# A change to a kernel

A Trainium2 kernel in raw Bass. Each change is traced through the code before it is run; then its result is given, and at the end why.

## The inputs

From the reference program:

~~~python
kernel_name = 'mk_adaln_ffn_d1_seqx_r4_c95fc1'
~~~

The reference program's inputs, by name, type and shape:

~~~text
x: float32 [32, 64, 1024]
itok_B_8_3872: int32 [32]
L0_cond_log_dt: float32 [64]
L0_cond_C: float32 [64, 64, 2]
L0_cond_log_A_real: float32 [64, 64]
L0_cond_A_imag: float32 [64, 64]
L0_cond_D: float32 [64]
L0_ffn_gate_qweight: int32 [128, 2752]
L0_ffn_gate_scales: float16 [8, 2752]
L0_ffn_gate_zeros: int32 [8, 344]
L0_ffn_up_qweight: int32 [128, 2752]
L0_ffn_up_scales: float16 [8, 2752]
L0_ffn_up_zeros: int32 [8, 344]
L0_ffn_down_qweight: int32 [344, 1024]
L0_ffn_down_scales: float16 [22, 1024]
L0_ffn_down_zeros: int32 [22, 128]
~~~

## The kernel

This version passes the check below. Parts that the changes do not touch are left out, as marked.

~~~python
from contextlib import ExitStack
import numpy as np
import concourse.bass as bass
from concourse import mybir
F32 = mybir.dt.float32
F32R = mybir.dt.float32r
F16 = mybir.dt.float16
BF16 = mybir.dt.bfloat16
I32 = mybir.dt.int32
U16 = mybir.dt.uint16
ALU = mybir.AluOpType
ACT = mybir.ActivationFunctionType
P = 128
B, H, L = 32, 64, 1024
NS = 64
HID, INTER, PACK, GROUP = 1024, 2752, 8, 128
# ... lines 17 to 23 stand in the diff
HALF = TOK // 2
HALF_G = NG // 2
KPAD = L + P
# ... lines 27 to 39 left out
MAGIC = float(1.5 * 2 ** 23)
TWO_PI = 2 * np.pi
PI1 = 6.28125
PI2 = float(np.float32(int((TWO_PI - PI1) * 2 ** 21) / 2 ** 21))
PI3 = float(np.float32(TWO_PI - PI1 - PI2))
# ... lines 45 to 47 left out
PI_BELOW = float(np.nextafter(np.float32(np.pi), np.float32(0)))
C_B, C_A, C_LCOL = 0, 32, 64
C_OFF, C_OFF_T, C_NHPI = 72, 73, 76
C_N = 80
def const_table():
    t = np.zeros((P, C_N), np.float32)
    t[:, C_B:C_B + 32] = np.arange(32)[::-1]
    t[:, C_A:C_A + 32] = 32 * np.arange(32)[::-1]
    t[:, C_LCOL:C_LCOL + KT] = P * np.arange(KT)[None, :] + np.arange(P)[::-1, None]
    real = np.arange(P) < NS
    t[:, C_OFF] = np.where(real, np.pi / 2, 0)
    t[:, C_OFF_T] = np.where(real, 0.25, 0)
    t[:, C_NHPI] = -np.pi / 2
    return t
# ... lines 62 to 67 stand in the diff
    def __init__(self, sem):
        self.sem, self.n = sem, 0
    def inc(self, ins):
        ins.then_inc(self.sem, 1)
        self.n += 1
    def value(self):
        return self.n
# ... lines 75 to 104 left out
def build_program(nc, x, itok, log_dt, C, log_A, A_imag, D, gq, gs, gz, uq, us, uz, dq, ds, dz,
# ... lines 106 to 110 left out
    with ExitStack() as ctx:
        def sb(name, shape, dt=F32):
            return ctx.enter_context(nc.sbuf_tensor(name, shape, dt))
        def sem(name):
            return ctx.enter_context(nc.semaphore(name))
        pair = [ctx.enter_context(nc.psum_tensor(f"pair{i}", [P, 2, 512], F32)) for i in range(4)]
        bank = [pair[i // 2][:, i % 2, :] for i in range(8)]
# ... lines 118 to 124 left out
        shifts = sb("shifts", [P, 2], I32)
        ident16 = sb("ident16", [P, P], F16)
        ident = sb("ident", [P, P])
        warm = sb("warm", [P, 1])
        with ExitStack() as over:
            def sbo(name, shape, dt=F32):
                return over.enter_context(nc.sbuf_tensor(name, shape, dt))
            u_all = sbo("u_all", [P, NG, KT, P])
            toep = sbo("toep", [P, TRING, L])
            size, theta, turns, arg = (sbo(n, [P, 16, 64]) for n in ("size", "theta", "turns", "arg"))
            right, left = theta[:, :, 0:32], theta[:, :, 32:64]
            cosine = turns[:, :, 0:32]
            k_sb = sbo("k_sb", [32, 16, 32])
            par = sbo("par", [P, 4, H])
            zero = sbo("zero", [H, P])
            with ExitStack() as early:
                def sbe(name, shape, dt=F32):
                    return early.enter_context(nc.sbuf_tensor(name, shape, dt))
                logs = sbe("logs", [H, 1 + NS])
                exps = sbe("exps", [H, 1 + NS])
                power = sbe("power", [H, 1 + NS])
                power_i = sbe("power_i", [H, 1 + NS], I32)
                rest = sbe("rest", [H, 1 + NS])
# ... lines 148 to 156 stand in the diff
            s_turn = sbo("s_turn", [P, 3, ROWS])
            s_rows = sbo("s_rows", [P, 3, 2, P], F16)
            s_full = sbo("s_full", [P, 3, 2, P])
# ... lines 160 to 163 left out
            tab = sbo("tab", [P, C_N])
# ... lines 165 to 184 left out
        ai_loaded, c_loaded, d_loaded = sem("ai_loaded"), sem("c_loaded"), sem("d_loaded")
        tab_in, ident_in_sb, lens_in = sem("tab_in"), sem("ident_in_sb"), sem("lens_in")
        x_loaded = [sem(f"x_loaded{i}") for i in range(NG)]
        logs_in, u_all_ready = sem("logs_in"), sem("u_all_ready")
# ... lines 189 to 195 stand in the diff
        u_turned, conv_mm, y_ready = sem("u_turned"), sem("conv_mm"), sem("y_ready")
        x1_cast, x1_split = sem("x1_cast"), sem("x1_split")
        rows_clear, rows_in, s_ready, s_turned = sem("rows_clear"), sem("rows_in"), sem("s_ready"), sem("s_turned")
# ... lines 199 to 205 stand in the diff
        q_loaded = [sem(f"q_loaded{i}") for i in range(QRING)]
        q_shifted, centered = sem("q_shifted"), sem("centered")
        gate_mm, gate_scaled, up_mm, up_scaled = sem("gate_mm"), sem("gate_scaled"), sem("up_mm"), sem("up_scaled")
        first_up_scaled = sem("first_up_scaled")
        narrow_first = sem("narrow_first")
        mid_done, midh_done, midl_done = sem("mid_done"), sem("midh_done"), sem("midl_done")
        down_mm, down_taken = sem("down_mm"), sem("down_taken")
        high_staged, high_stored, low_ready = sem("high_staged"), sem("high_stored"), sem("low_ready")
        high_in = [sem(f"high_in{i}") for i in range(KT)]
        o16_done = sem("o16_done")
        x_fin_in = [sem(f"x_fin_in{i}") for i in range(8)]
        last_mid, last_high, last_low = sem("last_mid"), sem("last_high"), sem("last_low")
        last_mm, last_taken = sem("last_mm"), sem("last_taken")
        last_scaled, last_summed = sem("last_scaled"), sem("last_summed")
        sum_mm, sum_copied = sem("sum_mm"), sem("sum_copied")
        last_turned, last_added = sem("last_turned"), sem("last_added")
        out_ready, out_stored = sem("out_ready"), [sem(f"out_stored{i}") for i in range(4)]
# ... lines 223 to 239 left out
        def x_rows(g):
            return bass.AP(x.tensor, g * (HG * L), [[H * L, B], [L, HG], [1, L]])
        def x_in(g):
            return u_all[:, g].rearrange("p c r -> p (c r)")
        def x_slot(hf, tt):
            if hf == 1 and tt >= 4:
                return q_in[tt - 4][:].rearrange("p g n -> p (g n)").bitcast(F32)
            return x_fin[:, tt % 4, :]
# ... lines 248 to 266 stand in the diff
                h0, n = CHUNKS[c]
                sp.wait_ge(k_sb_ready, c + 1)
                dst = bass.AP(kpad.tensor, h0 * KPAD, [[32, 32], [KPAD, n], [1, 32]])
                sp.dma_start(dst, k_sb[:, 0:n, :]).then_inc(k_stored, 16)
                sp.wait_ge(k_stored, 16 * (c + 1))
            def load_toeplitz(g):
                for hh in range(HG):
                    slot = HG * (g % 2) + hh
                    if g >= 2:
                        sp.wait_ge(conv_mm, (g - 2) * HG + hh + 1)
                    src = bass.AP(kpad.tensor, (g * HG + hh) * KPAD, [[1, P], [1, L]])
                    sp.dma_start(toep[:, slot, :], src).then_inc(t_loaded[slot], 16)
            def load_rows():
                sp.wait_ge(rows_clear, 2)
                for m, s in ((0, gs), (1, us)):
                    sp.dma_start(s_rows[:, m, 0, :],
                                 bass.AP(s.tensor, 0, [[P, 16], [INTER, G], [1, P]])).then_inc(rows_in, 16)
                    sp.dma_start(s_rows[0:5 * G, m, 1, :],
                                 bass.AP(s.tensor, 16 * P, [[P, 5], [INTER, G], [1, P]])).then_inc(rows_in, 16)
                    sp.dma_start(s_rows[5 * G:6 * G, 0, 1, M_TAIL * m:M_TAIL * m + M_TAIL],
                                 bass.AP(s.tensor, TAIL * P, [[INTER, G], [1, M_TAIL]])).then_inc(rows_in, 16)
                sp.dma_start(s_rows[:, 2, 0, :], bass.AP(ds.tensor, 0, [[P, P], [1, P]])).then_inc(rows_in, 16)
                sp.dma_start(s_rows[0:ROWS - P, 2, 1, :],
                             bass.AP(ds.tensor, P * P, [[P, ROWS - P], [1, P]])).then_inc(rows_in, 16)
                zw, row = P // PACK, INTER // PACK
                for m, z in ((0, gz), (1, uz)):
                    sp.dma_start(z_rows[:, m, 0, :],
                                 bass.AP(z.tensor, 0, [[zw, 16], [row, G], [1, zw]])).then_inc(rows_in, 16)
                    sp.dma_start(z_rows[0:5 * G, m, 1, :],
                                 bass.AP(z.tensor, 16 * zw, [[zw, 5], [row, G], [1, zw]])).then_inc(rows_in, 16)
                    sp.dma_start(z_rows[5 * G:6 * G, 0, 1, zw // 2 * m:zw // 2 * m + zw // 2],
                                 bass.AP(z.tensor, TAIL * zw, [[row, G], [1, zw // 2]])).then_inc(rows_in, 16)
# ... lines 299 to 310 stand in the diff
                    sp.dma_start(rows_back[e * TAIL:e * TAIL + TAIL, 15 - r],
                                 bass.AP(q.tensor, r * INTER, [[P, TAIL], [16 * INTER, G], [1, P]])
                                 ).then_inc(rows_back_in, 16)
                    sp.dma_start(rows_back[2 * TAIL, 15 - r, :, M_TAIL * e:M_TAIL * e + M_TAIL],
                                 bass.AP(q.tensor, r * INTER + P * TAIL, [[16 * INTER, G], [1, M_TAIL]])
                                 ).then_inc(rows_back_in, 16)
            def load_weights(m, tau):
# ... lines 318 to 333 left out
                else:
                    tile_at = 2 * TAIL if t == TAIL else "gu".index(m) * TAIL + t
                    sp.dma_start(q_in[slot][:].rearrange("p g n -> p (g n)"),
                                 bass.AP(rows_back.tensor, tile_at * 16 * G * P, [[G * P, 16], [0, PACK], [1, G * P]])
                                 ).then_inc(q_loaded[slot], 16)
                sp.dma_start(z_in[slot][:].rearrange("p g n -> p (g n)"),
                             bass.AP(zscr.tensor, ("gud".index(m) * ROWS + G * t) * P, [[0, P], [1, G * P]])
                             ).then_inc(q_loaded[slot], 16)
# ... lines 342 to 347 stand in the diff
                    sp.wait_ge(k_mm, NCH)
                    sp.wait_ge(x1_split, HALF_G)
# ... lines 350 to 362 left out
            def load_x(hf, tt):
                sp.dma_start(x_slot(hf, tt), x_rows(hf * HALF_G + tt)).then_inc(x_fin_in[tt if hf else tt % 4], 16)
# ... lines 365 to 415 left out
        def _(pool):
            pool.memset(d_row[:], 0.0).then_inc(d_clear, 1)
            pool.memset(zero[:], 0.0).then_inc(const_ready, 1)
            pool.memset(s_rows[:], 1.0).then_inc(rows_clear, 1)
# ... lines 420 to 425 stand in the diff
                pool.tensor_tensor(low_1[:, :, here], y_nat[:, g % 2], high[:, :, here].bitcast(F32), ALU.subtract
                                   ).then_inc(x1_split, 1)
            def split_mid(tau):
# ... lines 429 to 436 left out
                pool.tensor_tensor(low, whole, mid_h[0:n, tau % 2].bitcast(F32), ALU.subtract).then_inc(midl_done, 1)
                if is_tail(tau):
                    pool.wait_ge(midl_done, tau + 1)
            def split_second(kt):
                if kt:
                    pool.wait_ge(high_stored, 16 * kt)
                else:
                    pool.wait_ge(y_ready, 2 * NG)
# ... lines 445 to 463 left out
            for tb in range(2):
                here = slice(512 * tb, 512 * tb + 512)
                pool.wait_ge(last_high, tb + 1)
                pool.tensor_tensor(mid_h[M_TAIL:P, LAST % 2, here], sil[0:M_TAIL, tb],
                                   mid_h[0:M_TAIL, LAST % 2, here].bitcast(F32), ALU.subtract).then_inc(last_low, 1)
                pool.wait_ge(last_low, tb + 1)
            for e in BY_POOL:
                tb, hid = divmod(e, NH)
                here = slice(512 * tb, 512 * tb + 512)
                pool.wait_ge(last_scaled, pool_before(e) + 1)
                pool.wait_ge(down_taken, down_at(LAST - 1, hid) + 1)
# ... lines 475 to 534 stand in the diff
                for tb in range(2):
                    act.wait_ge(gate_mm, 2 * (G * tau + g) + tb + 1)
# ... lines 537 to 585 left out
        def _(dve):
            step = Count(dve_step)
            def do(*steps):
                for ins in steps:
                    step.inc(ins)
                dve.wait_ge(dve_step, step.value())
            def col(i):
                return tab[:, i:i + 1]
            dve.wait_ge(logs_in, 32)
            def times(out_, a_, b_):
                return dve.tensor_tensor(out_, a_, b_, ALU.mult)
            def fma(out_, a_, c, b_):
                return dve.scalar_tensor_tensor(out=out_, in0=a_, scalar=c, in1=b_, op0=ALU.mult, op1=ALU.add)
            def series(p, r):
                yield dve.tensor_scalar(p, r, 1 / 5040.0, None, ALU.mult)
                for c in (1 / 720.0, 1 / 120.0, 1 / 24.0, 1 / 6.0, 0.5, 1.0):
                    yield dve.scalar_tensor_tensor(out=p, in0=p, scalar=c, in1=r, op0=ALU.add, op1=ALU.mult)
            do(dve.tensor_scalar(logs[:], logs[:], -87.0, 88.0, ALU.max, ALU.min))
            do(dve.tensor_scalar(power[:], logs[:], 1 / LN2, None, ALU.mult))
            do(dve.tensor_scalar(power[:], power[:], MAGIC, MAGIC, ALU.add, ALU.subtract))
            do(fma(rest[:], power[:], -LN2_1, logs[:]), dve.tensor_scalar(power_i[:], power[:], 127.0, None, ALU.add))
            do(fma(rest[:], power[:], -LN2_2, rest[:]),
               dve.tensor_scalar(power_i[:], power_i[:], 23, None, ALU.logical_shift_left))
            for ins in series(exps[:], rest[:]):
                do(ins)
# ... lines 611 to 678 stand in the diff
                do(fma(a, tu, -PI2, a))
                do(fma(a, tu, -PI3, a))
# ... lines 681 to 697 stand in the diff
                if c > 0:
                    dve.wait_ge(k_stored, c * 16)
                do(dve.tensor_copy(k_sb[:, 0:n], k_ps[0:32, 0:32 * n].rearrange("p (h b) -> p h b", h=n)))
                d_piece = bass.AP(d_row[:].tensor, h0, [[H, 32], [1, n], [1, 1]])
                dve.tensor_tensor(k_sb[:, 0:n, 31:32], k_sb[:, 0:n, 31:32], d_piece, ALU.add).then_inc(k_sb_ready, 1)
            def take_conv(g):
                if 2 <= g < HALF_G:
                    dve.wait_ge(x1_split, g - 1)
                for k in range(2):
                    here = 0 if g < HALF_G else P * (g - HALF_G)
                    rows = y_nat[:, g % 2] if g < HALF_G else y2[:]
                    dve.wait_ge(conv_mm, g * HG + 2 * k + 2)
                    dve.tensor_tensor(
# ... lines 711 to 713 left out
                        ALU.mult).then_inc(y_ready, 1)
            def unpack_rows():
# ... lines 716 to 718 left out
                for a in range(4):
                    ins = dve.tensor_scalar(raw.rearrange("p (w a) -> p w a", a=4)[:, :, a], words, 4 * a, 15,
# ... lines 721 to 726 left out
                dve.tensor_tensor(s_full[:, 0:2], s_rows[:, 0:2], s_none[:], ALU.add).then_inc(s_ready, 1)
# ... lines 728 to 783 left out
            def take_down(tau, hid):
                hf, t = divmod(tau, NT)
                at = down_at(tau, hid)
# ... lines 787 to 793 left out
                else:
                    dve.wait_ge(down_taken, down_at(tau - 1, hid) + 1)
                    dve.scalar_tensor_tensor(out=acc[:, hid, :], in0=ps, scalar=scale, in1=acc[:, hid, :],
                                             op0=ALU.mult, op1=ALU.add).then_inc(down_taken, 1)
            def multiply_last(tb):
                n0, r0 = P - M_TAIL, G * TAIL + G - 1
                dve.wait_ge(gate_scaled, 2 * G * TILES - 1 + tb)
                dve.scalar_tensor_tensor(out=sil[0:M_TAIL, tb], in0=gate_ps[n0:P, tb], scalar=ratio[n0:P, 0, r0:r0 + 1],
                                         in1=sil[n0:P, tb], op0=ALU.mult, op1=ALU.mult).then_inc(last_mid, 1)
            def take_last(e):
                tb, hid = divmod(e, NH)
                here = slice(512 * tb, 512 * tb + 512)
                dve.wait_ge(last_mm, e + 1)
                dve.wait_ge(down_taken, down_at(LAST - 1, hid) + 1)
                dve.scalar_tensor_tensor(out=o16[:, hid, here], in0=last_ps(e),
                                         scalar=s_down[:, NH * TAIL + hid:NH * TAIL + hid + 1], in1=acc[:, hid, here],
                                         op0=ALU.mult, op1=ALU.add).then_inc(last_taken, 1)
            def finish_last(tt):
# ... lines 812 to 814 left out
                dve.tensor_tensor(to, last_turn_ps(tt), to, ALU.add).then_inc(last_added, 1)
            def finish(j):
                at = turn_at(j)
                dve.wait_ge(down_mm, at + 1)
                for i in range(2):
                    tt = 2 * j + i
                    dve.wait_ge(x_fin_in[tt % 4], 16 * (tt // 4 + 1))
                    to = x_slot(0, tt)
# ... lines 823 to 840 stand in the diff
                    take_kernel(chunk_begun_at(g - 2))
                take_conv(g)
# ... lines 843 to 849 stand in the diff
                    unpack_rows()
                if g == 7:
                    take_scales()
                if g == 13:
                    dve.wait_ge(shifts_in, 16)
# ... lines 855 to 857 left out
            for tau in range(TILES):
                for g in range(G):
# ... lines 860 to 875 left out
                    if tau == 0:
                        if g < G - 1:
                            scale_first_up(g)
                        if g < 6:
                            m, at = (("d", 0), ("g", 1), ("u", 1))[g // 2]
# ... lines 881 to 911 left out
                finish_last(tt)
        @block.tensor
# ... lines 914 to 943 stand in the diff
                g, half_ = hc * 4 + q, q % 2
                for hh in range(HG):
                    if g < 2 and hh == 1:
                        multiply_kernel(1 + g)
                    if hh == 3 and chunk_begun_at(g - 2) is not None:
                        multiply_kernel(chunk_begun_at(g - 2))
                    n = HG * g + hh
# ... lines 951 to 957 stand in the diff
                    for d in range(KT):
                        mm = pe.matmul(
                            conv_ps[half_][k][:, base + B * d:base + 256],
                            toep[:, slot, P * (KT - 1 - d):P * (KT - d)],
                            u_all[:, g, 0:KT - d, B * hh:B * hh + B],
                            start=(d == 0), stop=(d == KT - 1))
                    mm.then_inc(conv_mm, 1)
            def turn_scales():
                pe.wait_ge(s_ready, 2)
                pe.wait_ge(u_all_ready, 2 * NG)
                for m in range(3):
                    to = s_ps[m // 2][:, 256 * (m % 2):256 * (m % 2) + ROWS]
                    pe.transpose(to[:, 0:P], s_full[:, m, 0, :], ident[:])
# ... lines 971 to 983 stand in the diff
                hf, t = divmod(tau, NT)
                if g == 0:
# ... lines 986 to 992 left out
                for tb in range(2):
# ... lines 994 to 997 left out
                    for part, rows in enumerate(parts_of(tau)):
                        mm = pe.matmul(gate_ps[:, tb, :], w["g"][tau % 2][:, g, :],
                                       rows[:, g, 512 * tb:512 * tb + 512],
                                       start=g == 0 and part == 0, stop=part == 1, skip_group_check=g > 0)
                    mm.then_inc(gate_mm, 1)
            def up(tau, g):
                if g == 0:
# ... lines 1005 to 1007 left out
                    if tau == 0:
                        pe.wait_ge(y_ready, 2 * NG - 2)
                for tb in range(2):
# ... lines 1011 to 1016 left out
                    for part, rows in enumerate(parts_of(tau)):
                        mm = pe.matmul(up_ps(tau)[:, tb, :], w["u"][full_before(tau) % 2][:, g, :],
# ... lines 1019 to 1021 left out
            def down(tau, hid):
                at = down_at(tau, hid)
# ... lines 1024 to 1033 left out
                for tb in range(2):
                    for part, mid in enumerate(parts):
                        mm = pe.matmul(unit_ps(tau, hid)[:, tb, :], w["d"][tau % 2][:, P * hid:P * hid + P],
# ... lines 1037 to 1065 left out
            def rows_second(tt):
                taken_before(NH)
                for hid in range(NH):
                    mm = pe.matmul(sum_ps(tt)[:, hid // 4, P * (hid % 4):P * (hid % 4) + P],
# ... lines 1070 to 1072 left out
            def turn_last(tt):
                taken_before(2 * NH)
                for hid in range(NH):
                    mm = pe.transpose(last_turn_ps(tt)[:, P * hid:P * hid + P], o16[:, hid, P * tt:P * tt + P], ident16[:])
                mm.then_inc(last_turned, 1)
            def turn_out(j):
                at = turn_at(j)
# ... lines 1080 to 1083 left out
                for i in range(2):
                    to = down_ps[at % 2][:, i, :].bitcast(F16)
                    for hid in range(NH):
                        mm = pe.transpose(to[:, P * hid:P * hid + P],
# ... lines 1088 to 1147 left out
~~~

## The check

Each version is built for the chip and then run in the instruction-level simulator with its race detector on. The run must end, and the outputs must be finite and agree with the reference within bounds. A version can fail by a data race, a semaphore race, a deadlock, NaN or inf, wrong values, a read of memory that it has not written, or a refusal by the build. The simulator fills memory that was never written with NaN and refuses most reads of bytes that still belong to an earlier tile.

## Change 1, to the kernel above

~~~diff
--- before.py
+++ after.py
@@ -17,7 +17,7 @@
 KT = L // P
 HG = 4
 NG = H // HG
-HC = 8
+HEAD_TURNS = 12
 CHUNKS = ((0, 4), (4, 4), (8, 8), (16, 8), (24, 8), (32, 8), (40, 8), (48, 8), (56, 8))
 NCH = len(CHUNKS)
 TOK = B * H
@@ -62,6 +62,8 @@
 def shift_table():
     p = np.arange(P)
     return (4 * np.stack([(P - 1 - p) % PACK, p % PACK], 1)).astype(np.int32)
+def place_of(c):
+    return (0, 4, 8)[c] if c < 3 else 8 * ((c + 1) % 2), CHUNKS[c][1]
 def chunk_begun_at(g):
     return next((c for c, (h0, n) in enumerate(CHUNKS) if c >= 3 and h0 // HG - 4 == g), None)
 class Count:
@@ -148,9 +150,12 @@
                 c_in = sbe("c_in", [H, NS, 2])
                 ai_in = sbe("ai_in", [H, NS])
                 dt, eA = exps[:, 0:1], exps[:, 1:1 + NS]
-                (are, are_arg, aim, exp_are, half_aim, arg_s, arg_c, sn, cs, em1, t1, t2, t3, zr, zi, inv) = (
-                    sbe(n, [H, NS]) for n in ("are", "are_arg", "aim", "exp_are", "half_aim", "arg_s", "arg_c", "sn",
-                                              "cs", "em1", "t1", "t2", "t3", "zr", "zi", "inv"))
+                (are, aim, exp_are, half_aim, arg_s, arg_c, sn, cs, t1, t2, t3, zr, p1, p2, p3, p4, inv) = (
+                    sbe(n, [H, NS]) for n in ("are", "aim", "exp_are", "half_aim", "arg_s", "arg_c", "sn", "cs", "t1",
+                                              "t2", "t3", "zr", "p1", "p2", "p3", "p4", "inv"))
+                norm, em1, near, far, near_0, c_re, c_im, w_re, w_im, v1, v2 = (
+                    sbe(n, [H, NS]) for n in ("norm", "em1", "near", "far", "near_0", "c_re", "c_im", "w_re", "w_im",
+                                              "v1", "v2"))
             y_nat = sbo("y_nat", [P, 2, KT, P])
             with ExitStack() as once:
                 par_h = once.enter_context(nc.sbuf_tensor("par_h", [H, 4, 2, NS], F32))
@@ -189,7 +194,11 @@
         t_loaded = [sem(f"t_loaded{i}") for i in range(TRING)]
         k_stored, zero_stored, const_ready = sem("k_stored"), sem("zero_stored"), sem("const_ready")
         dve_step = sem("dve_step")
-        f_args, f_done = sem("f_args"), sem("f_done")
+        pool_step = sem("pool_step")
+        are_ready, aim_ready, first_args, first_done = sem("are_ready"), sem("aim_ready"), sem("first_args"), sem("first_done")
+        norm_ready, inv_ready, w_ready, em_ready = sem("norm_ready"), sem("inv_ready"), sem("w_ready"), sem("em_ready")
+        sizes_ready, sizes_done = sem("sizes_ready"), sem("sizes_done")
+        angles_ready, angles_done = sem("angles_ready"), sem("angles_done")
         par_ready, par_turned = sem("par_ready"), sem("par_turned")
         lr_ready, k_mm, k_sb_ready = sem("lr_ready"), sem("k_mm"), sem("k_sb_ready")
         d_clear, rows_back_in = sem("d_clear"), sem("rows_back_in")
@@ -199,7 +208,9 @@
         scales_ready = sem("scales_ready")
         z_ready, z_stored, shifts_in, ident16_ready = (
             sem("z_ready"), sem("z_stored"), sem("shifts_in"), sem("ident16_ready"))
-        turn_ps = bank[0:2]
+        turn_ps = bank[0:2] + bank[4:6]
+        def turned_in(g, k):
+            return turn_ps[(2 * g + k) % 4 if g < HEAD_TURNS else k]
         conv_ps = [bank[2:4], bank[4:6]]
         k_ps, par_ps = bank[6], bank[7]
         s_ps = bank[0:2]
@@ -248,19 +259,16 @@
         block = ctx.enter_context(nc.Block())
         @block.sync
         def _(sp):
-            sp.dma_start(logs[:, 0:1], log_dt.rearrange("(h o) -> h o", o=1)).then_inc(logs_in, 16)
             sp.dma_start(logs[:, 1:1 + NS], log_A).then_inc(logs_in, 16)
             sp.dma_start(ai_in[:], A_imag).then_inc(ai_loaded, 16)
+            sp.dma_start(c_in[:], C).then_inc(c_loaded, 16)
             sp.dma_start(tab[:], ctab).then_inc(tab_in, 16)
-            sp.dma_start(x_in(0), x_rows(0)).then_inc(x_loaded[0], 16)
-            sp.dma_start(ident[:], ident_in).then_inc(ident_in_sb, 16)
-            sp.dma_start(x_in(1), x_rows(1)).then_inc(x_loaded[1], 16)
-            sp.dma_start(c_in[:], C).then_inc(c_loaded, 16)
-            sp.dma_start(x_in(2), x_rows(2)).then_inc(x_loaded[2], 16)
+            for g in range(3, 6):
+                sp.dma_start(x_in(g), x_rows(g)).then_inc(x_loaded[g], 16)
             sp.wait_ge(d_clear, 1)
             sp.dma_start(d_row[31:32, :], D.rearrange("(o h) -> o h", o=1)).then_inc(d_loaded, 16)
             sp.dma_start(lens_i[:], bass.AP(itok.tensor, 0, [[0, P], [1, B]])).then_inc(lens_in, 16)
-            for g in range(3, NG):
+            for g in range(6, HEAD_TURNS):
                 sp.dma_start(x_in(g), x_rows(g)).then_inc(x_loaded[g], 16)
             sp.wait_ge(zero_stored, 16)
             def store_kernels(c):
@@ -299,12 +307,14 @@
                 sp.dma_start(z_rows[:, 2, 0, :], bass.AP(dz.tensor, 0, [[zw, P], [1, zw]])).then_inc(rows_in, 16)
                 sp.dma_start(z_rows[0:ROWS - P, 2, 1, :],
                              bass.AP(dz.tensor, P * zw, [[zw, ROWS - P], [1, zw]])).then_inc(rows_in, 16)
-            sp.dma_start(shifts[:], stab).then_inc(shifts_in, 16)
-            load_rows()
             store_kernels(0)
             load_toeplitz(0)
+            for g in range(HEAD_TURNS, HEAD_TURNS + 2):
+                sp.dma_start(x_in(g), x_rows(g)).then_inc(x_loaded[g], 16)
             store_kernels(1)
             load_toeplitz(1)
+            for g in range(HEAD_TURNS + 2, NG):
+                sp.dma_start(x_in(g), x_rows(g)).then_inc(x_loaded[g], 16)
             loads = 0
             def turn_rows(r):
                 for e, q in ((0, gq), (1, uq)):
@@ -342,6 +352,9 @@
             for g in range(NG - 2):
                 if g == 0:
                     store_kernels(2)
+                if g == 1:
+                    sp.dma_start(shifts[:], stab).then_inc(shifts_in, 16)
+                    load_rows()
                 if chunk_begun_at(g - 2) is not None:
                     store_kernels(chunk_begun_at(g - 2))
                 if g == NG - 4:
@@ -420,6 +433,44 @@
             pool.memset(z_rows[:], 0).then_inc(rows_clear, 1)
             pool.wait_ge(const_ready, 1)
             pool.dma_start(kpad[:, L:KPAD], zero[:]).then_inc(zero_stored, 16)
+            step = Count(pool_step)
+            def do(*steps):
+                for ins in steps:
+                    step.inc(ins)
+                pool.wait_ge(pool_step, step.value())
+            def both(out_, a_, b_, op):
+                return pool.tensor_tensor(out_, a_, b_, op)
+            pool.wait_ge(ai_loaded, 16)
+            pool.wait_ge(c_loaded, 16)
+            cr, ci = c_in[:, :, 0], c_in[:, :, 1]
+            do(both(norm[:], ai_in[:], ai_in[:], ALU.mult), both(c_re[:], ci, ai_in[:], ALU.mult),
+               both(c_im[:], cr, ai_in[:], ALU.mult))
+            pool.wait_ge(are_ready, 1)
+            do(pool.tensor_scalar(near_0[:], are[:], -0.25, 0.25, ALU.max, ALU.min),
+               both(v1[:], eA, eA, ALU.mult))
+            do(pool.tensor_scalar(near[:], near_0[:], 1 / 5040.0, 1 / 720.0, ALU.mult, ALU.add),
+               both(v2[:], cr, eA, ALU.mult))
+            both(norm[:], norm[:], v1[:], ALU.add).then_inc(norm_ready, 1)
+            for c in (1 / 120.0, 1 / 24.0, 1 / 6.0, 0.5, 1.0):
+                do(both(near[:], near[:], near_0[:], ALU.mult))
+                do(pool.tensor_scalar(near[:], near[:], c, None, ALU.add))
+            do(both(near[:], near[:], near_0[:], ALU.mult))
+            do(pool.tensor_scalar(near_0[:], are[:], -0.25, None, ALU.is_ge))
+            pool.wait_ge(first_done, 1)
+            do(both(near[:], near[:], near_0[:], ALU.mult),
+               pool.tensor_scalar(far[:], exp_are[:], 1.0, None, ALU.subtract),
+               pool.tensor_scalar(near_0[:], near_0[:], -1.0, 1.0, ALU.mult, ALU.add))
+            do(both(far[:], far[:], near_0[:], ALU.mult))
+            both(em1[:], near[:], far[:], ALU.add).then_inc(em_ready, 1)
+            do(both(v1[:], ci, eA, ALU.mult), both(c_re[:], c_re[:], v2[:], ALU.subtract))
+            do(both(c_im[:], c_im[:], v1[:], ALU.add))
+            pool.wait_ge(inv_ready, 1)
+            both(w_re[:], c_re[:], inv[:], ALU.mult).then_inc(w_ready, 1)
+            both(w_im[:], c_im[:], inv[:], ALU.mult).then_inc(w_ready, 1)
+            pool.wait_ge(aim_ready, 1)
+            for n in range(2):
+                pool.tensor_copy(par_h[:, 0, n, :], are[:]).then_inc(par_ready, 1)
+                pool.tensor_copy(par_h[:, 1, n, :], aim[:]).then_inc(par_ready, 1)
             for g in range(HALF_G):
                 pool.wait_ge(x1_cast, g + 1)
                 here = slice(P * g, P * g + P)
@@ -475,60 +526,57 @@
                 pool.tensor_tensor(o16[:, hid, here], scaled(e), acc[:, hid, here], ALU.add).then_inc(last_summed, 1)
         @block.scalar
         def _(act):
+            act.dma_start(logs[:, 0:1], log_dt.rearrange("(h o) -> h o", o=1)).then_inc(logs_in, 16)
+            act.dma_start(ident[:], ident_in).then_inc(ident_in_sb, 16)
+            for g in range(3):
+                act.dma_start(x_in(g), x_rows(g)).then_inc(x_loaded[g], 16)
+            def sizes(v, at, n):
+                act.wait_ge(sizes_ready, v)
+                act.activation(size[:, at:at + n], size[:, at:at + n], ACT.Exp).then_inc(sizes_done, 1)
+            def angles(c):
+                at, n = place_of(c)
+                act.wait_ge(angles_ready, c + 1)
+                act.activation(arg[:, at:at + n], arg[:, at:at + n], ACT.Sin).then_inc(angles_done, 1)
+                act.activation(cosine[:, at:at + n], cosine[:, at:at + n], ACT.Sin, bias=tab[:, C_NHPI:C_NHPI + 1]
+                               ).then_inc(angles_done, 1)
+            def take_turned(g, k):
+                act.wait_ge(u_turned, 2 * g + k + 1)
+                act.copy(u_all[:, g, 4 * k:4 * k + 4, :].rearrange("p c (h b) -> p c h b", h=HG),
+                         turned_in(g, k).rearrange("p (c b h) -> p c h b", c=4, h=HG)).then_inc(u_all_ready, 1)
+            def take_rows(g0, g1):
+                for g in range(g0, g1):
+                    for k in range(2):
+                        take_turned(g, k)
+            act.wait_ge(are_ready, 1)
+            act.activation(exp_are[:], are[:], ACT.Exp).then_inc(first_done, 1)
             act.wait_ge(ident_in_sb, 16)
-            act.copy(ident16[:], ident[:]).then_inc(ident16_ready, 1)
-            act.wait_ge(ident16_ready, 1)
-            def functions_first(i):
-                act.wait_ge(f_args, i + 1)
-                if i == 0:
-                    act.activation(exp_are[:], are_arg[:], ACT.Exp).then_inc(f_done, 1)
-                elif i == 1:
-                    act.activation(sn[:], arg_s[:], ACT.Sin).then_inc(f_done, 1)
-                else:
-                    act.activation(cs[:], arg_c[:], ACT.Sin).then_inc(f_done, 1)
-            def functions_exp(c):
-                n = CHUNKS[c][1]
-                act.wait_ge(f_args, c * 2 + 4)
-                act.activation(size[:, 0:n], size[:, 0:n], ACT.Exp).then_inc(f_done, 1)
-            def functions_sin(c):
-                n = CHUNKS[c][1]
-                act.wait_ge(f_args, c * 2 + 5)
-                act.activation(arg[:, 0:n], arg[:, 0:n], ACT.Sin).then_inc(f_done, 1)
-                act.activation(cosine[:, 0:n], cosine[:, 0:n], ACT.Sin, bias=tab[:, C_NHPI:C_NHPI + 1]).then_inc(f_done, 1)
-            def take_turned(g):
-                for k in range(2):
-                    act.wait_ge(u_turned, 2 * g + k + 1)
-                    act.copy(u_all[:, g, 4 * k:4 * k + 4, :].rearrange("p c (h b) -> p c h b", h=HG),
-                             turn_ps[k].rearrange("p (c b h) -> p c h b", c=4, h=HG)).then_inc(u_all_ready, 1)
-            take_turned(0)
-            functions_first(0)
-            act.activation(warm[:], ident16[:, 0:1], ACT.Sin)
-            take_turned(1)
-            functions_first(1)
-            functions_first(2)
-            for g in range(2, 7):
-                take_turned(g)
-            functions_exp(0)
-            take_turned(7)
-            functions_sin(0)
-            take_turned(8)
-            take_turned(9)
-            functions_exp(1)
-            take_turned(10)
-            take_turned(11)
-            functions_sin(1)
-            take_turned(12)
-            functions_exp(2)
-            functions_sin(2)
+            act.activation(warm[:], ident[:, 0:1], ACT.Sin)
+            act.wait_ge(first_args, 1)
+            act.activation(sn[:], arg_s[:], ACT.Sin).then_inc(first_done, 1)
+            act.wait_ge(first_args, 2)
+            act.activation(cs[:], arg_c[:], ACT.Sin).then_inc(first_done, 1)
+            take_rows(0, 4)
+            sizes(1, 0, 8)
+            act.activation(warm[:], ident[:, 0:1], ACT.Sin)
+            take_turned(4, 0)
+            angles(0)
+            take_turned(4, 1)
+            take_rows(5, 10)
+            angles(1)
+            take_rows(10, HEAD_TURNS)
+            sizes(2, *place_of(2))
+            angles(2)
             for g in range(NG):
-                if g < 3:
-                    take_turned(13 + g)
+                if HEAD_TURNS + g < NG:
+                    take_rows(HEAD_TURNS + g, HEAD_TURNS + g + 1)
                 if g < HALF_G:
                     act.wait_ge(y_ready, 2 * g + 2)
                     act.copy(high[:, :, P * g:P * g + P], y_nat[:, g % 2]).then_inc(x1_cast, 1)
                 if chunk_begun_at(g) is not None:
-                    functions_exp(chunk_begun_at(g))
-                    functions_sin(chunk_begun_at(g))
+                    sizes(chunk_begun_at(g), *place_of(chunk_begun_at(g)))
+                    angles(chunk_begun_at(g))
+                if g == 4:
+                    act.copy(ident16[:], ident[:]).then_inc(ident16_ready, 1)
             act.activation(warm[:], tab[:, 0:1], ACT.Silu)
             def scale_gate(tau, g):
                 hf, t = divmod(tau, NT)
@@ -611,68 +659,57 @@
             do(dve.scalar_tensor_tensor(out=exps[:], in0=exps[:], scalar=1.0, in1=power_i[:].bitcast(F32),
                                         op0=ALU.add, op1=ALU.mult))
             dve.wait_ge(ai_loaded, 16)
-            do(dve.tensor_scalar(are[:], eA, dt, -1.0, ALU.mult, ALU.mult),
-               dve.tensor_scalar(aim[:], ai_in[:], dt, None, ALU.mult),
-               times(inv[:], eA, eA), times(t3[:], ai_in[:], ai_in[:]))
-            dve.tensor_copy(are_arg[:], are[:]).then_inc(f_args, 1)
-            do(dve.tensor_scalar(half_aim[:], aim[:], 0.5, None, ALU.mult),
-               dve.tensor_scalar(t2[:], are[:], -0.25, 0.25, ALU.max, ALU.min),
-               dve.tensor_tensor(inv[:], inv[:], t3[:], ALU.add))
-            poly = series(em1[:], t2[:])
+            dve.tensor_scalar(are[:], eA, dt, -1.0, ALU.mult, ALU.mult).then_inc(are_ready, 1)
+            dve.tensor_scalar(aim[:], ai_in[:], dt, None, ALU.mult).then_inc(aim_ready, 1)
+            dve.wait_ge(aim_ready, 1)
+            do(dve.tensor_scalar(half_aim[:], aim[:], 0.5, None, ALU.mult))
             do(dve.tensor_scalar(t1[:], half_aim[:], 1 / TWO_PI, None, ALU.mult),
-               dve.tensor_scalar(zr[:], half_aim[:], 1 / TWO_PI, 0.25, ALU.mult, ALU.add),
-               dve.reciprocal(inv[:], inv[:]), next(poly))
+               dve.tensor_scalar(zr[:], half_aim[:], 1 / TWO_PI, 0.25, ALU.mult, ALU.add))
             do(dve.tensor_scalar(t1[:], t1[:], MAGIC, MAGIC, ALU.add, ALU.subtract),
-               dve.tensor_scalar(zr[:], zr[:], MAGIC, MAGIC, ALU.add, ALU.subtract), next(poly))
-            do(fma(arg_s[:], t1[:], -PI1, half_aim[:]), fma(arg_c[:], zr[:], -PI1, half_aim[:]), next(poly))
-            do(fma(arg_s[:], t1[:], -PI2, arg_s[:]), fma(arg_c[:], zr[:], -PI2, arg_c[:]), next(poly))
-            do(fma(arg_s[:], t1[:], -PI3, arg_s[:]), fma(arg_c[:], zr[:], -PI3, arg_c[:]), next(poly))
-            do(dve.tensor_scalar(arg_c[:], arg_c[:], 0.25 * TWO_PI, PI_BELOW, ALU.add, ALU.min), next(poly))
-            dve.tensor_scalar(arg_s[:], arg_s[:], -PI_BELOW, PI_BELOW, ALU.max, ALU.min).then_inc(f_args, 1)
-            dve.tensor_scalar(arg_c[:], arg_c[:], -PI_BELOW, None, ALU.max).then_inc(f_args, 1)
-            do(next(poly))
-            dve.wait_ge(f_done, 1)
-            do(dve.tensor_scalar(t1[:], exp_are[:], 1.0, None, ALU.subtract),
-               dve.tensor_tensor(half_aim[:], t2[:], are[:], ALU.is_equal))
-            do(times(em1[:], em1[:], half_aim[:]), dve.tensor_scalar(zi[:], half_aim[:], -1.0, 1.0, ALU.mult, ALU.add))
-            do(times(t1[:], t1[:], zi[:]))
-            dve.wait_ge(f_done, 3)
-            do(dve.tensor_tensor(em1[:], em1[:], t1[:], ALU.add),
-               dve.scalar_tensor_tensor(out=t3[:], in0=sn[:], scalar=-2.0, in1=sn[:], op0=ALU.mult, op1=ALU.mult),
+               dve.tensor_scalar(zr[:], zr[:], MAGIC, MAGIC, ALU.add, ALU.subtract))
+            do(fma(arg_s[:], t1[:], -PI1, half_aim[:]), fma(arg_c[:], zr[:], -PI1, half_aim[:]))
+            do(fma(arg_s[:], t1[:], -PI2, arg_s[:]), fma(arg_c[:], zr[:], -PI2, arg_c[:]))
+            do(fma(arg_s[:], t1[:], -PI3, arg_s[:]), fma(arg_c[:], zr[:], -PI3, arg_c[:]))
+            dve.tensor_scalar(arg_s[:], arg_s[:], -PI_BELOW, PI_BELOW, ALU.max, ALU.min).then_inc(first_args, 1)
+            do(dve.tensor_scalar(arg_c[:], arg_c[:], 0.25 * TWO_PI, PI_BELOW, ALU.add, ALU.min))
+            dve.tensor_scalar(arg_c[:], arg_c[:], -PI_BELOW, None, ALU.max).then_inc(first_args, 1)
+            dve.wait_ge(norm_ready, 1)
+            dve.reciprocal(inv[:], norm[:]).then_inc(inv_ready, 1)
+            dve.wait_ge(first_done, 3)
+            do(dve.scalar_tensor_tensor(out=t3[:], in0=sn[:], scalar=-2.0, in1=sn[:], op0=ALU.mult, op1=ALU.mult),
                dve.scalar_tensor_tensor(out=zr[:], in0=sn[:], scalar=2.0, in1=cs[:], op0=ALU.mult, op1=ALU.mult))
+            dve.wait_ge(em_ready, 1)
             do(dve.scalar_tensor_tensor(out=t2[:], in0=t3[:], scalar=1.0, in1=em1[:], op0=ALU.add, op1=ALU.mult),
                times(zr[:], zr[:], exp_are[:]))
             do(dve.tensor_tensor(t1[:], t3[:], t2[:], ALU.add))
-            do(times(arg_s[:], zr[:], ai_in[:]), times(t3[:], t1[:], eA),
-               times(arg_c[:], zr[:], eA), times(t2[:], t1[:], ai_in[:]))
-            do(dve.tensor_tensor(zr[:], arg_s[:], t3[:], ALU.subtract),
-               dve.scalar_tensor_tensor(out=zi[:], in0=arg_c[:], scalar=-1.0, in1=t2[:], op0=ALU.mult,
-                                        op1=ALU.subtract))
-            do(times(zr[:], zr[:], inv[:]), times(zi[:], zi[:], inv[:]))
-            dve.wait_ge(c_loaded, 16)
-            cr, ci = c_in[:, :, 0], c_in[:, :, 1]
-            do(times(t1[:], cr, zr[:]), times(t2[:], ci, zi[:]), times(t3[:], cr, zi[:]), times(em1[:], ci, zr[:]))
-            do(dve.tensor_tensor(t1[:], t1[:], t2[:], ALU.subtract), dve.tensor_tensor(t3[:], t3[:], em1[:], ALU.add))
-            for n in range(2):
-                dve.tensor_copy(par_h[:, 0, n, :], are[:]).then_inc(par_ready, 1)
-                dve.tensor_copy(par_h[:, 1, n, :], aim[:]).then_inc(par_ready, 1)
-                dve.tensor_scalar(par_h[:, 2, n, :], t1[:], 2.0 - 4.0 * n, None, ALU.mult).then_inc(par_ready, 1)
-                dve.tensor_scalar(par_h[:, 3, n, :], t3[:], 2.0 - 4.0 * n, None, ALU.mult).then_inc(par_ready, 1)
+            dve.wait_ge(w_ready, 2)
+            def twice(out_, a_, b_):
+                return dve.scalar_tensor_tensor(out=out_, in0=a_, scalar=2.0, in1=b_, op0=ALU.mult, op1=ALU.mult)
+            do(twice(p1[:], t1[:], w_re[:]), twice(p2[:], zr[:], w_im[:]),
+               twice(p3[:], t1[:], w_im[:]), twice(p4[:], zr[:], w_re[:]))
+            dve.tensor_tensor(par_h[:, 2, 0, :], p1[:], p2[:], ALU.add).then_inc(par_ready, 1)
+            dve.scalar_tensor_tensor(out=par_h[:, 2, 1, :], in0=p1[:], scalar=-1.0, in1=p2[:], op0=ALU.mult,
+                                     op1=ALU.subtract).then_inc(par_ready, 1)
+            dve.tensor_tensor(par_h[:, 3, 0, :], p4[:], p3[:], ALU.subtract).then_inc(par_ready, 1)
+            dve.tensor_tensor(par_h[:, 3, 1, :], p3[:], p4[:], ALU.subtract).then_inc(par_ready, 1)
             dve.wait_ge(par_turned, 1)
             do(dve.tensor_copy(par[:], par_ps[:, 0:4 * H].rearrange("p (v h) -> p v h", v=4)))
-            def wide(v, c, n):
-                h0, channels = CHUNKS[c]
+            def wide(v, h0, channels, n):
                 return bass.AP(par[:].tensor, h0 + v * H, [[4 * H, P], [1, channels], [0, n]])
-            def exponents(c):
-                return bass.AP(tab[:].tensor, C_B, [[C_N, P], [0, CHUNKS[c][1]], [1, 64]])
-            def arguments(c):
-                n = CHUNKS[c][1]
-                if c:
-                    dve.wait_ge(lr_ready, c)
-                    dve.wait_ge(k_mm, c)
-                dve.tensor_tensor(size[:, 0:n], wide(0, c, 64), exponents(c), ALU.mult).then_inc(f_args, 1)
-                do(dve.tensor_tensor(theta[:, 0:n], wide(1, c, 64), exponents(c), ALU.mult))
-                a, th, tu = arg[:, 0:n], theta[:, 0:n], turns[:, 0:n]
+            def exponents(channels):
+                return bass.AP(tab[:].tensor, C_B, [[C_N, P], [0, channels], [1, 64]])
+            def exp_sizes(h0, at, n):
+                dve.tensor_tensor(size[:, at:at + n], wide(0, h0, n, 64), exponents(n), ALU.mult
+                                  ).then_inc(sizes_ready, 1)
+            def turn_angles(c):
+                h0, (at, n) = CHUNKS[c][0], place_of(c)
+                if c >= 3:
+                    dve.wait_ge(k_mm, c - 1)
+                    exp_sizes(h0, at, n)
+                do(dve.tensor_tensor(theta[:, at:at + n], wide(1, h0, n, 64), exponents(n), ALU.mult))
+            def reduce_angles(c):
+                at, n = place_of(c)
+                a, th, tu = arg[:, at:at + n], theta[:, at:at + n], turns[:, at:at + n]
                 do(dve.tensor_scalar(tu, th, 1 / TWO_PI, col(C_OFF_T), ALU.mult, ALU.add))
                 do(dve.tensor_scalar(tu, tu, MAGIC, MAGIC, ALU.add, ALU.subtract))
                 do(fma(a, tu, -PI1, th))
@@ -681,17 +718,19 @@
                 do(dve.tensor_scalar(a, a, col(C_OFF), PI_BELOW, ALU.add, ALU.min))
                 do(dve.tensor_scalar(a, a, -PI_BELOW, None, ALU.max))
                 b = a[:, :, 32:64]
-                dve.scalar_tensor_tensor(out=cosine[:, 0:n], in0=b, scalar=-1.0, in1=b, op0=ALU.mult, op1=ALU.max
-                                         ).then_inc(f_args, 1)
+                dve.scalar_tensor_tensor(out=cosine[:, at:at + n], in0=b, scalar=-1.0, in1=b, op0=ALU.mult, op1=ALU.max
+                                         ).then_inc(angles_ready, 1)
             def combine(c):
-                n = CHUNKS[c][1]
-                a, b = arg[:, 0:n, 32:64], cosine[:, 0:n]
-                dve.wait_ge(f_done, c * 3 + 6)
-                dve.tensor_tensor(right[:, 0:n], size[:, 0:n, 0:32], arg[:, 0:n, 0:32], ALU.mult)
-                do(dve.tensor_tensor(a, a, wide(2, c, 32), ALU.mult))
-                do(dve.tensor_tensor(b, b, wide(3, c, 32), ALU.mult))
+                h0, (at, n) = CHUNKS[c][0], place_of(c)
+                here = slice(at, at + n)
+                a, b = arg[:, here, 32:64], cosine[:, here]
+                dve.wait_ge(sizes_done, max(c, 1))
+                dve.wait_ge(angles_done, 2 * c + 2)
+                dve.tensor_tensor(right[:, here], size[:, here, 0:32], arg[:, here, 0:32], ALU.mult)
+                do(dve.tensor_tensor(a, a, wide(2, h0, n, 32), ALU.mult))
+                do(dve.tensor_tensor(b, b, wide(3, h0, n, 32), ALU.mult))
                 do(dve.tensor_tensor(a, a, b, ALU.subtract))
-                dve.tensor_tensor(left[:, 0:n], a, size[:, 0:n, 32:64], ALU.mult).then_inc(lr_ready, 1)
+                dve.tensor_tensor(left[:, here], a, size[:, here, 32:64], ALU.mult).then_inc(lr_ready, 1)
             def take_kernel(c):
                 h0, n = CHUNKS[c]
                 dve.wait_ge(k_mm, c + 1)
@@ -823,18 +862,23 @@
                     dve.tensor_tensor(to, down_ps[at % 2][:, i, :].bitcast(F16), to, ALU.add
                                       ).then_inc(out_ready if i == 0 else down_taken, 1)
             dve.wait_ge(tab_in, 16)
-            arguments(0)
-            combine(0)
+            exp_sizes(0, 0, 8)
+            turn_angles(0)
+            reduce_angles(0)
             dve.wait_ge(lens_in, 16)
             do(dve.tensor_copy(lens[:], lens_i[:]))
+            combine(0)
+            turn_angles(1)
+            dve.wait_ge(d_loaded, 16)
+            take_kernel(0)
+            reduce_angles(1)
             for c in range(KT):
                 dve.tensor_scalar(mask_t[:, c, :], lens[:], col(C_LCOL + c), None, ALU.is_gt)
-            dve.wait_ge(d_loaded, 16)
-            take_kernel(0)
-            arguments(1)
             combine(1)
+            exp_sizes(8, 8, 8)
+            turn_angles(2)
             take_kernel(1)
-            arguments(2)
+            reduce_angles(2)
             combine(2)
             for g in range(NG):
                 if chunk_begun_at(g - 2) is not None:
@@ -843,7 +887,8 @@
                 if g == 0:
                     take_kernel(2)
                 if chunk_begun_at(g) is not None:
-                    arguments(chunk_begun_at(g))
+                    turn_angles(chunk_begun_at(g))
+                    reduce_angles(chunk_begun_at(g))
                 if chunk_begun_at(g - 1) is not None:
                     combine(chunk_begun_at(g - 1))
                 if g == 3:
@@ -914,30 +959,31 @@
         def _(pe):
             pe.wait_ge(ident_in_sb, 16)
             def turn(g):
+                pe.wait_ge(x_loaded[g], 16)
                 for k in range(2):
-                    if k == 0:
-                        pe.wait_ge(x_loaded[g], 16)
-                    if g:
-                        pe.wait_ge(u_all_ready, 2 * g + k - 1)
+                    n = 2 * g + k
+                    if n >= 4:
+                        pe.wait_ge(u_all_ready, n - 3 if g < HEAD_TURNS else n - 1)
                     for c in range(4 * k, 4 * k + 4):
-                        mm = pe.transpose(turn_ps[k][:, P * (c % 4):P * (c % 4) + P], x_in(g)[:, P * c:P * c + P],
+                        mm = pe.transpose(turned_in(g, k)[:, P * (c % 4):P * (c % 4) + P], x_in(g)[:, P * c:P * c + P],
                                           ident[:])
                     mm.then_inc(u_turned, 1)
-            for g in range(6):
+            for g in range(3):
                 turn(g)
             pe.wait_ge(par_ready, 8)
             for v in range(4):
                 mm = pe.transpose(par_ps[:, v * H:(v + 1) * H], par_h[:, v, :, :].rearrange("p n s -> p (n s)"),
                                   ident[0:H, 0:H])
             mm.then_inc(par_turned, 1)
-            for g in range(6, 10):
+            for g in range(3, 7):
                 turn(g)
             def multiply_kernel(c):
                 pe.wait_ge(lr_ready, c + 1)
                 if c:
                     pe.wait_ge(k_sb_ready, c)
-                for h in range(CHUNKS[c][1]):
-                    mm = pe.matmul(k_ps[0:32, 32 * h:32 * h + 32], left[:, h, :], right[:, h, :],
+                at, n = place_of(c)
+                for h in range(n):
+                    mm = pe.matmul(k_ps[0:32, 32 * h:32 * h + 32], left[:, at + h, :], right[:, at + h, :],
                                    start=True, stop=True)
                 mm.then_inc(k_mm, 1)
             def convolve(hc, q):
@@ -951,7 +997,7 @@
                     slot, k = n % TRING, hh // 2
                     pe.wait_ge(t_loaded[slot], 16 * (n // TRING + 1))
                     if hh == 0:
-                        pe.wait_ge(u_all_ready, 2 * g + 2)
+                        pe.wait_ge(u_all_ready, 2 * HEAD_TURNS if g == 1 else 2 * g + 2)
                     if hh % 2 == 0 and g >= 2:
                         pe.wait_ge(y_ready, g * 2 + k - 3)
                     base = 256 * (hh % 2)
@@ -971,13 +1017,14 @@
                     mm = pe.transpose(to[:, P:ROWS], s_full[0:ROWS - P, m, 1, :], ident[0:ROWS - P, 0:ROWS - P])
                 mm.then_inc(s_turned, 1)
             multiply_kernel(0)
-            for g in range(10, 13):
+            for g in range(7, HEAD_TURNS):
                 turn(g)
+            multiply_kernel(1)
             for hc in range(NG // 4):
                 for q in range(4):
                     convolve(hc, q)
-                    if 4 * hc + q < 3:
-                        turn(13 + q)
+                    if HEAD_TURNS + 4 * hc + q < NG:
+                        turn(HEAD_TURNS + 4 * hc + q)
                     if 4 * hc + q == 5:
                         turn_scales()
             def gate(tau, g):
~~~

### Trace

1. The diff, hunk by hunk.
 - Constants: `HC` goes, `HEAD_TURNS = 12` comes.
 - `place_of(c)`: 0, 4, 8, then 0 or 8 by parity, indexing `size`, `theta`, `turns`, `arg`.
 - `early` tensors: 16 of `[H, NS]` become 17 + 11 = 28.
 - Semaphores: `f_args`/`f_done` are split into many; `pool_step` is new.
 - `turn_ps` gains banks 4 and 5 for g < 12.
 - SP: load order changed; `load_rows` moves to loop trip g == 1.
 - Pool: takes over `norm`, `near`, `far`, `em1`, `c_re`, `c_im`, `w_re`, `w_im` and part of `par_h`.
 - ACT: early loads, `sizes`, `angles`, and a later `ident16`.
 - DVE: parameter arithmetic, chunk functions and their order.
 - PE: `turn` waits, `multiply_kernel` offsets, an added `multiply_kernel(1)` before the convolutions, and turns placed at 12 + g.

2. Parameter algebra. Is the new form the same product? With A = -eA + i·ai, C·conj(A) has real part ci·ai - cr·eA, which is `c_re`, and imaginary part -(cr·ai + ci·eA), which is minus `c_im`. Multiplying by t1 + i·zr gives t1·w_re + zr·w_im (p1 + p2) and zr·w_re - t1·w_im (p4 - p3). The factor 2 is in `twice`, and the n = 1 copies are the negatives. The polynomial runs 1/5040, 1/720, then 1/120 to 1.0, then a last multiply by x. The algebra holds.

3. Semaphore counts of this part. `first_done` goes to 3 (exp, sn, cs), and DVE waits for 3. `w_ready` reaches 2. `par_ready` gets 4 increments from Pool and 4 from DVE, and PE waits for all 8. `logs_in` gets 16 + 16, and 32 is awaited. These close.

4. Storage of the `early` tensors. They leave scope before `y_nat = sbo("y_nat", [P, 2, KT, P])`, so their bytes are reused. In bytes per partition, `y_nat` is 2·8·128·4 = 8192, and `par_h` (4·2·64·4 = 2048) is entered right after it. Before the change `early` held 5·260 = 1300, `c_in` 512, `ai_in` 256 and 16·256 = 4096: 6164 in all, inside `y_nat`'s 8192. Now it holds 2068 + 28·256 = 9236, which is 1044 past the end of `y_nat`.
 Which tensors lie there? After 2068 and 17·256 the offset is 6420. From there: `norm` 6420, `em1` 6676, `near` 6932, `far` 7188, `near_0` 7444, `c_re` 7700, `c_im` 7956, `w_re` 8212, `w_im` 8468, `v1` 8724, `v2` 8980 to 9236. If freed space is handed out again from the same start, as the nested scopes imply, `par_h[:, 0, 0]` is 8192 to 8448 and `par_h[:, 0, 1]` is 8448 to 8704. They lie over `w_re` and `w_im`. Padding of the 260-byte tensors would only push the tail further.

5. Is the overlap ordered? Pool issues `both(w_re[:], ...).then_inc(w_ready, 1)`, the same for `w_im`, then `pool.wait_ge(aim_ready, 1)`, met long before, then `pool.tensor_copy(par_h[:, 0, n, :], are[:])`. DVE reads `w_re` and `w_im` in `twice(...)` after `dve.wait_ge(w_ready, 2)`. Nothing makes Pool wait for those DVE reads, since `par_ready` runs the other way. Pool's write and DVE's read of the same bytes are unordered. This finding depends on the reuse of scope space.

6. PE kernel multiplications. How many times does chunk 1 run? The new line `multiply_kernel(1)` stands before `for hc in range(NG // 4)`. Inside `convolve`, outside every hunk, the lines `if g < 2 and hh == 1:` and `multiply_kernel(1 + g)` remain. So the order is multiply 0, multiply 1, then in convolve g = 0 at hh = 1 multiply 1 again, then multiply 2 at g = 1. `place_of` does not alter that.

7. The second `multiply_kernel(1)` traced. Its waits are `pe.wait_ge(lr_ready, 2)` and `pe.wait_ge(k_sb_ready, 1)`, both already met by the first call. It writes `k_ps` (bank 6). DVE's `take_kernel(1)` waits `k_mm` >= 2, met by the first call, and copies `k_ps` to `k_sb`.
 Could the Toeplitz wait before it order the pair? At g = 0, hh = 0, PE waits `t_loaded[0]` >= 16, which follows `store_kernels(0)` and needs only `k_sb_ready` >= 1. That says nothing about `take_kernel(1)`, which needs 2. So PE's write of bank 6 and DVE's read of it are unordered. The Trainium skill's PSUM page says a TensorE write and a VectorE read of one bank and quadrant must be kept apart by a semaphore.

8. Follow the counts onward. The duplicate brings `k_mm` to 3 while bank 6 holds chunk 1. DVE's `take_kernel(2)` waits `k_mm` >= 3, so it can take chunk 1's kernel as chunk 2's. Real `multiply_kernel(2)` waits `lr_ready` >= 3 and `k_sb_ready` >= 2, neither of which covers that read, and can also write the bank under it. For chunk 3, `turn_angles` waits `k_mm` >= 2, already met by the first call, and writes `theta[:, 0:8]`. The repeated multiply reads `left` and `right` at 4 to 8 there, another unordered pair. Wrong values would follow, but the unordered accesses come before them.

9. Turn banks. For g < 12 the bank index is n % 4, and n waits `u_all_ready` >= n - 3, so the copy of n - 4 is done. At n = 24 the wait is 23, and bank 0's last user was n = 20. Convolve g = 0 uses banks 2 and 3. g = 1 uses 4 and 5 after `2 * HEAD_TURNS` = 24 copies, so all head turns are taken. Closed.

10. Hang check. ACT `angles(1)` needs `reduce_angles(1)`, after `take_kernel(0)`, after multiply 0, after turn(6). ACT's `take_rows(5, 10)` needs turn 9, issued by PE after multiply 0, which needs `combine(0)` and `angles(0)`, earlier on ACT. `load_rows` at SP trip 1 precedes the loads for g = 3, and DVE unpacks at g == 3. No cycle shows.

11. Weighing. Two separate faults lead to unordered accesses. In the parameter stage, `par_h` lies over `w_re` and `w_im`, with Pool writing and DVE reading; this is met first and rests on scope reuse. In the kernel stage, chunk 1 is multiplied twice with no order against DVE's read of bank 6; this rests on printed lines alone. The forecast is a data race.

Verdict before the run: it fails with a data race (chance of passing: 3 in 100).

### Result

The version read memory that it had not written, or went out of bounds.

~~~text
RuntimeError: Attempt to read data for sbuf tensor w_re (id: 56) accessed memory that's potentially conflicting with
  - par_h (line 161, 
~~~

## Trying a fix

Steps 4 and 5 found it: `w_re`, the tensor the message names, lies under `par_h`, whose bytes Pool fills before DVE has read it. The message is cut after line 161. The repair places late-read tensors lower. Steps 6 to 8's second multiplication of chunk 1 is mended too.

~~~diff
--- before.py
+++ after.py
@@ -151,10 +151,10 @@
                 ai_in = sbe("ai_in", [H, NS])
                 dt, eA = exps[:, 0:1], exps[:, 1:1 + NS]
-                (are, aim, exp_are, half_aim, arg_s, arg_c, sn, cs, t1, t2, t3, zr, p1, p2, p3, p4, inv) = (
-                    sbe(n, [H, NS]) for n in ("are", "aim", "exp_are", "half_aim", "arg_s", "arg_c", "sn", "cs", "t1",
+                (are, aim, exp_are, arg_s, arg_c, sn, cs, t1, t2, t3, zr, p1, p2, p3, p4, inv) = (
+                    sbe(n, [H, NS]) for n in ("are", "aim", "exp_are", "arg_s", "arg_c", "sn", "cs", "t1",
                                               "t2", "t3", "zr", "p1", "p2", "p3", "p4", "inv"))
-                norm, em1, near, far, near_0, c_re, c_im, w_re, w_im, v1, v2 = (
-                    sbe(n, [H, NS]) for n in ("norm", "em1", "near", "far", "near_0", "c_re", "c_im", "w_re", "w_im",
-                                              "v1", "v2"))
+                c_re, c_im, w_re, w_im, em1, near, far, half_aim, near_0, norm, v1, v2 = (
+                    sbe(n, [H, NS]) for n in ("c_re", "c_im", "w_re", "w_im", "em1", "near", "far", "half_aim",
+                                              "near_0", "norm", "v1", "v2"))
             y_nat = sbo("y_nat", [P, 2, KT, P])
             with ExitStack() as once:
@@ -990,6 +990,6 @@
                 g, half_ = hc * 4 + q, q % 2
                 for hh in range(HG):
-                    if g < 2 and hh == 1:
-                        multiply_kernel(1 + g)
+                    if g == 1 and hh == 1:
+                        multiply_kernel(2)
                     if hh == 3 and chunk_begun_at(g - 2) is not None:
                         multiply_kernel(chunk_begun_at(g - 2))
~~~

The bytes past 8192 now hold `half_aim`, `near_0`, `norm`, `v1` and `v2`. Their last reads finish before `inv_ready` or an earlier Pool step wait lets Pool reach `par_h`. The space total stays 9236. Each chunk is multiplied once, so the `k_mm` counts fit `take_kernel` and `turn_angles`. The risk is in the allocator's unseen padding, which could put `far` past the edge as well, and in faults among the many new counts that the first stop hid. Chance of passing: 72 in 100.

The patched version passed the check.

The pass confirms that this order of the scope with `multiply_kernel(2)` alone runs clean; it was not run on a chip, and neither hunk was tested alone. It takes `w_re` and `w_im` out from under `par_h` with no added wait and gives up nothing of the change. `early` still ends at 9236 unpadded, past 8192, so the cure rests on which tensors close the list. That the allocator reuses the space from the same start remains an inference.

## Why change 1 failed

The rule comes from the scopes and the message: a scope's space is handed on when it closes, and once a later tensor has written bytes there, the simulator refuses most reads of them through the earlier one. Before the change all of `early` lay under `y_nat`, which DVE first writes in `take_conv(0)`, after `par_turned`. In the patched version the tensors past 8192 have had their last use before Pool passes `inv_ready`. On a chip DVE could multiply by `are` instead of `w_re`; not run.

The trace in hindsight. Steps 4 and 5 reached the cause with correct sums. Step 11 went wrong in naming it: "The forecast is a data race". It took unordered accesses to be reported as a race. The check's text also says that the simulator refuses most reads of bytes that still belong to an earlier tile, and steps 4 and 5 had just put two tensors on one address, with Pool's write and DVE's read unordered, so an ownership refusal was among the reports to expect.

Step 8 has a false part: `turn_angles` for chunk 3 comes on DVE after `take_conv(0)`, which waits `conv_mm`. Those convolution matmuls follow the repeated `multiply_kernel(1)` on PE, and matmuls complete in program order, so `theta` is not rewritten under it.

The second fault, `multiply_kernel(1 + g)` repeating chunk 1 over bank 6 with no wait for `take_kernel(1)` to have read it, stands on the printed lines, but no run showed it by itself. The patched version removes it with `if g == 1 and hh == 1:` and `multiply_kernel(2)`.

To carry over. When tensors are added to a scope whose space later tensors reuse, lay the later tensors over the scope's offsets in turn, and ask of each whether it can be written while the bytes beneath it are still to be read. Sharing bytes is no fault in itself; where a read through the earlier tensor can come after a write through the later one, count an ownership refusal among the reports to expect, not only a race.
